# A change to a kernel

A Trainium2 kernel in raw Bass. Each change is traced through the code before it is run; then its result is given, and at the end why.

## The inputs

From the reference program:

~~~python
kernel_name = 'mk_gnn_ffn_d1_gnn_r8_2a9615'
~~~

The reference program's inputs, by name, type and shape:

~~~text
x: float32 [1250, 1024]
src: int32 [20000]
dst: int32 [20000]
edge_type_8: int32 [20000]
L0_gnn_weight: float32 [8, 1024, 1024]
L0_gnn_root: float32 [1024, 1024]
L0_gnn_bias: float32 [1024]
L0_gnn_w_gate: float32 [2048, 1024]
L0_gnn_b_gate: float32 [1024]
L0_ffn_weight: float32 [1024, 1024]
L0_ffn_gamma: float32 [1024]
L0_ffn_beta: float32 [1024]
~~~

## The kernel

This version passes the check below. Parts that the changes do not touch are left out, as marked.

~~~python
import contextlib
from contextlib import ExitStack
import concourse.bass as bass
from concourse import mybir
F32, F32R = mybir.dt.float32, mybir.dt.float32r
F16, BF16, I32 = mybir.dt.float16, mybir.dt.bfloat16, mybir.dt.int32
ALU = mybir.AluOpType
ACT = mybir.ActivationFunctionType
AX = mybir.AxisListType
P = 128
N, D, R, E = 1250, 1024, 8, 20000
TP = 125
NT = N // TP
KT = D // P
H = 512
NH = D // H
EC = E // TP
PAIRS = (E + NT * (2 * P - 1)) // (2 * P)
CH = 2 * PAIRS
AHEAD = 4
GS = 2 * AHEAD
CHX = CH + GS
STG = 4
NB = 5
LN_EPS = 1e-5
MAGIC = 1.5 * 2.0 ** 23
assert PAIRS % AHEAD == 0 and EC % NB == 0
def build(nc, x, src, dst, etype, wall, bias, bgate, wffn, gamma, beta, out):
    ctx = ExitStack()
    with ctx:
        def sb(name, shape, dt):
            return ctx.enter_context(nc.sbuf_tensor(name, shape, dt))
        def sem(name):
            return ctx.enter_context(nc.semaphore(name))
        y_dram = [nc.dram_tensor(f"y_dram{j}", [R * N, H], F32, kind="Internal").ap() for j in range(NH)]
        rz_dram = nc.dram_tensor("rz_dram", [2 * NH * N, H], F32, kind="Internal").ap()
        agg_dram = nc.dram_tensor("agg_dram", [N, H], F32, kind="Internal").ap()
        inv_dram = nc.dram_tensor("inv_dram", [P * NT * R, 1], F32, kind="Internal").ap()
        tern_dram = nc.dram_tensor("tern_dram", [KT * P, D], BF16, kind="Internal").ap()
        y2_dram = nc.dram_tensor("y2_dram", [N, D], F32, kind="Internal").ap()
        xn_dram = nc.dram_tensor("xn_dram", [N, D], F32, kind="Internal").ap()
        xt_hi = sb("xt_hi", [P, KT, N], F32R)
        xt_lo = sb("xt_lo", [P, KT, N], F32R)
        w_hi = sb("w_hi", [P, 2, KT, H], F32R)
        w_lo = sb("w_lo", [P, 2, KT, H], F32R)
        w_stage = sb("w_stage", [P, STG, H], F32)
        agg = sb("agg", [P, NT, H], F32)
        gath = sb("gath", [P, 6, H], F32)
# ... lines 49 to 58 left out
        ident_b = sb("ident_b", [P, P], BF16)
        idx_slot = sb("idx_slot", [P, AHEAD, 2, 2], I32)
        w_slot = sb("w_slot", [P, GS, 1], F32)
        mv = sb("mv", [P, NT, 2], F32)
# ... lines 63 to 65 left out
        def bank(name):
            return ctx.enter_context(nc.psum_tensor(name, [P, H], F32))
# ... lines 68 to 74 left out
        MB = len(mb)
        big = agg[:, :, :].rearrange("p t c -> p (t c)")
        gbig = gath[:, :, :].rearrange("p s c -> p (s c)")
        T = [big[:, i * D:(i + 1) * D] for i in range(5)]
        G = [gbig[:, i * D:(i + 1) * D] for i in range(3)]
        EV = evict[:, :, :].rearrange("p s c -> p (s c)")
# ... lines 81 to 103 left out
        part_out = sem("part_out")
        w_landed = [sem(f"w_landed{i}") for i in range(STG)]
        w_first = [sem(f"w_first{k}") for k in range(KT)]
        w_hi_done = sem("w_hi_done")
        w_lo_done = sem("w_lo_done")
        last_lo = sem("last_lo")
        y_ready = sem("y_ready")
# ... lines 111 to 117 left out
        scratch_free = sem("scratch_free")
        agg_set = sem("agg_set")
        agg_out = sem("agg_out")
        icopy = sem("icopy")
# ... lines 122 to 175 left out
        OHW = NB * (P + 2 * CH + CH + TP + 3 + NT * R)
        def batch_slot(s):
            at, res = s * OHW, []
            for w in (P, 2 * CH, CH, TP + 3, NT * R):
                res.append(big16[:, at:at + NB * w].rearrange("p (c w) -> p c w", c=NB))
                at += NB * w
            return res
        batches = [batch_slot(0), batch_slot(1)]
# ... lines 184 to 186 left out
        WS = w_stage[:, :, :].rearrange("p s c -> p (s c)")
        A = [G[0], G[1]]
# ... lines 189 to 196 left out
        E_ORDER = [NT - 2, NT - 1] + list(range(NT - 2))
# ... lines 198 to 200 left out
        XA = T + G + [X0, X1]
        TRANSPOSE_AT = {(0, 1): 1, (1, 5): 2, (2, 3): 3, (3, 3): 4, (4, 5): 5, (5, 1): 6, (5, 5): 7, (6, 1): 8, (6, 5): 9}
        LN_GROUPS = ((0, 2), (2, 5), (5, NT))
        first_stage = [w_stage[:, 2, :], w_stage[:, 3, :], evict[:, 0, :], evict[:, 1, :]] + [w_stage[:, k, :] for k in range(STG)]
        cntt, capt, base, delta_t, cap_i, tmp10 = (sm[:, 10 * i:10 * i + 10] for i in range(6))
        one_rstd = capt
# ... lines 207 to 217 left out
        f = lambda ap: ap.bitcast(F32)
        pairs_b1 = [0] + [2 if m % 4 == 3 and m < 32 else 1 for m in range(1, 4 * NT - 3)] + [0] * 3
        pairs_c1 = [0] * 2 + [3, 2] * (NT - 1)
        pairs_c2 = [3, 2] * (NT - 2) + [3] + [0] * 3
        assert 2 * sum(pairs_b1) == PAIRS and sum(pairs_c1) + sum(pairs_c2) == PAIRS
        LOOPS = (
            (0, 1, 2, None, None),
# ... lines 225 to 228 left out
        ROOT_R = 17
        def stored(u):
            return (u - 1 if isinstance(u, int) and u > ROOT_R else u) * NT
        def loop(eng, iters):
            return eng.Fori(0, iters) if iters > 1 else contextlib.nullcontext(0)
        def sorts(n, s, m):
            return n == 2 and s * NT + m < EC // NB // 2
        block = ctx.enter_context(nc.Block())
        def with_pairs(n, s, m):
            pairs = LOOPS[n][3]
            if pairs is None:
                return []
            at = sum(pairs[:s * NT + m])
            return range(at, at + pairs[s * NT + m])
        def with_chunks(n, s, m):
            pairs = with_pairs(n, s, m)
            if not pairs:
                return []
            first, last = 2 * pairs[0], 2 * (pairs[-1] + 1)
            if LOOPS[n][4] == 1:
                if len(pairs) == 2:
                    first -= 1
                elif last < 2 * sum(LOOPS[n][3]):
                    last -= 1
            return range(first, last)
        def places(count):
            return PLACES.get(count, [KT - 1 - (count - 1 - q) * 6 // count for q in range(count)])
        PLACES = {5: (2, 3, 5, 6, 7)}
        def before(n):
            return sum(lp[1] * sum(lp[3]) for lp in LOOPS[:n] if lp[3] and lp[4] == LOOPS[n][4])
        def lo_half(dve, n0, t):
            for h in range(2):
                dve.wait_ge(tr_hi, n0 + h + 1)
                dst3 = (xt_lo[:, 4 * h:4 * h + 4, t * TP:(t + 1) * TP])
                hi3 = f(xt_hi[:, 4 * h:4 * h + 4, t * TP:(t + 1) * TP])
                dve.tensor_tensor(dst3, tb[h][:, 0:4 * TP].rearrange("p (k n) -> p k n", k=4), hi3,
                                  ALU.subtract).then_inc(tr_lo, 1)
        @block.sync
        def _(sp):
            def load_w(g, k):
                sp.dma_start(w_stage[:, k % STG, :], wall[g * P:(g + 1) * P, :]).then_inc(w_landed[k % STG], 16)
            def load_x(t):
                sp.dma_start(XA[t][0:TP, :], rows(x, t)).then_inc(s_x[t], 16)
            def load_first(k):
                if k >= 6:
                    sp.wait_ge(w_lo_done, k - 5)
                sp.dma_start(first_stage[k], wall[k * P:(k + 1) * P, :]).then_inc(w_first[k], 16)
            for t in range(2):
# ... lines 277 to 284 left out
            for t in range(4, NT):
                load_x(t)
            for n, (first, iters, units, _, half) in enumerate(LOOPS):
                table, t0 = ((y_dram[0], 0), (y_dram[1], 8), (rz_dram, 16))[0 if first < 8 else 1 if first < 16 else 2]
                with loop(sp, iters) as i:
                    for s in range(units):
                        u = i * units + (first + s)
                        for m in range(NT):
                            if m < KT:
                                sp.wait_ge(w_lo_done, u * KT + (KT + m - STG + 1))
                                sp.dma_start(w_stage[:, m % STG, :], wall[bass.ds(u * (KT * P) + (KT + m) * P, P), :]
                                             ).then_inc(w_landed[m % STG], 16)
                            if n == 0 and s == 0 and m == 7:
                                sp.wait_ge(tr_lo, 2 * NT)
                                for a, t in ((src, ei[0]), (dst, ei[1]), (etype, ex[11].bitcast(I32))):
                                    sp.dma_start(t, a.rearrange("(p c) -> p c", p=TP)).then_inc(s_edges, 16)
                            if (n, s) != (4, 1):
                                sp.wait_ge(y_free, stored(u) + (m + 3))
                                sp.dma_start(table[bass.ds(i * (units * N) + ((first - t0 + s) * N + m * TP), TP), :],
                                             evict[0:TP, m % 2, :]).then_inc(y_stored[m % 2], 16)
                            if (n, s, m) == (5, 0, 4):
                                sp.wait_ge(u_summed, 16)
                                for t in range(2):
                                    sp.dma_start(U_left[t][0:TP, :], rz_dram[t * TP:(t + 1) * TP, :]).then_inc(ul_in, 16)
                            if (n, s) == (5, 1) and m >= 6:
                                sp.wait_ge(w_lo_done, 21 * KT + m - 6 - STG + 1)
                                load_w(21 * KT + m - 6, m - 6)
                            if (n, s, m) == (5, 1, 8):
                                sp.wait_ge(agg_added, 2 * PAIRS + MB)
                                for t in (2, 3):
                                    sp.dma_start(U_left[t][0:TP, :], rz_dram[t * TP:(t + 1) * TP, :]).then_inc(ul2_in, 16)
                                sp.dma_start(rz_dram[N:2 * N, :].rearrange("(t p) c -> p t c", p=TP), agg[0:TP, :, :]
                                             ).then_inc(ur_out, 16)
                            if n == 1 and s == 1 and m < KT:
                                sp.wait_ge(tern_c, m + 1)
                                sp.dma_start(tern_dram[m * P:(m + 1) * P, :], tern_out[m % 2]
                                             ).then_inc(tern_st[m % 2], 16)
            def load_u(t):
                sp.dma_start(A[t % 2][0:TP, :].rearrange("p (u c) -> p u c", u=2), rz_v[t * TP:(t + 1) * TP, 0:2, :]
                             ).then_inc(a_in[t % 2], 16)
            def load_xd(t):
                sp.dma_start(Xx[t % 2][0:TP, :], rows(x, t)).then_inc(x_in[t % 2], 16)
            def load_z(t):
                sp.dma_start(Zz[t % 2][0:TP, :].rearrange("p (u c) -> p u c", u=2), rz_v[t * TP:(t + 1) * TP, 2:4, :]
                             ).then_inc(z_in[t % 2], 16)
# ... lines 330 to 335 left out
            load_z(1)
            for k in range(STG, KT):
                sp.wait_ge(last_lo, k - STG + 1)
                load_w(21 * KT + k, k)
            for t in range(2, NT + 2):
# ... lines 341 to 372 left out
        def _(pe):
            def transpose_tile(src_tile, n0):
                for h in range(2):
                    if n0 + h >= 2:
                        pe.wait_ge(tr_lo, n0 + h - 1)
                    for q in range(4):
                        ins = pe.transpose(tb[h][:, q * TP:(q + 1) * TP],
                                           src_tile[0:TP, (4 * h + q) * P:(4 * h + q + 1) * P], ident[0:TP, 0:TP])
                    ins.then_inc(tr_ready, 1)
            def transpose_u(t):
                for h, part in enumerate((U_left[t][0:TP, :], agg[0:TP, t, :])):
                    pe.wait_ge(tr_lo, 2 * NT + 2 * t + h - 1)
                    for q in range(4):
                        ins = pe.transpose(tb[h][:, q * TP:(q + 1) * TP], part[:, q * P:(q + 1) * P], ident[0:TP, 0:TP])
                    ins.then_inc(tr_ready, 1)
            def ranks():
                w2 = 2 * EC
                pe.wait_ge(s_const, 7)
                pe.wait_ge(oh_tile, 1)
                for q in range(NT // 2):
                    for n, tri, m in ((2 * q, ones_b, P), (2 * q + 1, low_tri, TP)):
                        if n >= 2:
                            pe.wait_ge(rank_used, n - 1)
                        pe.matmul(ab[n % 2][0:m, 0:w2], tri[:, 0:m], oh_t[:, q * w2:(q + 1) * w2], start=True, stop=True
                                  ).then_inc(rank_ready, 1)
            def chunk(c, e, pair, b):
                pe.wait_ge(msg_lo_done, c + 1)
                if e == 0:
                    pe.wait_ge(agg_added, pair + 1)
                pe.matmul(mb[b][0:TP, :], onehot[:, e, 0:TP], msg_hi[:, e, :], start=e == 0, stop=False)
                pe.matmul(mb[b][0:TP, :], onehot[:, e, 0:TP], msg_lo[:, e, :], start=False, stop=e == 1
                          ).then_inc(agg_mm, 1)
            def sort_batch(b, s):
                ohl, rhs, _, ohlow, oh80 = batches[s]
                pe.wait_ge(oh_ready, b + 1)
                for c in range(NB):
                    end = c == NB - 1
                    pe.matmul(perm_b[:, 0:2 * CH], ohl[:, c, :], rhs[:, c, :], start=False, stop=end, skip_group_check=True)
                    ins = pe.matmul(cnt_b[0:TP, 0:NT * R], ohlow[:, c, 0:TP], oh80[:, c, :], start=False, stop=end,
                                    skip_group_check=True)
                ins.then_inc(oh_used, 1)
            def products(bank_j, s, k, m):
                xh, xl = xt_hi[:, k, m * TP:(m + 1) * TP], xt_lo[:, k, m * TP:(m + 1) * TP]
                o = bank_j[0:TP, :]
                pe.matmul(o, xh, w_hi[:, s, k, :], start=k == 0, stop=False)
                pe.matmul(o, xh, w_lo[:, s, k, :], start=False, stop=False)
                return pe.matmul(o, xl, w_hi[:, s, k, :], start=False, stop=k == KT - 1)
            pe.wait_ge(s_const, 5)
            for n, (first, iters, units, pairs, half) in enumerate(LOOPS):
                with loop(pe, iters) as i:
                    for s in range(units):
                        for m in range(NT):
                            u = i * units + (first + s)
                            if n == 0 and s == 0:
                                if m == 0:
                                    pe.wait_ge(xl_ready, 1)
                                    transpose_tile(XA[0], 0)
                                pe.wait_ge(tr_lo, 2 * (m + 1))
                            todo = [(i * (2 * sum(pairs)) + (2 * before(n) + c + half * CH), c % 2,
                                     i * sum(pairs) + (before(n) + c // 2 + half * PAIRS), (before(n) + c // 2) % MB)
                                    for c in with_chunks(n, s, m)]
                            if (n, s) == (4, 1) and m >= 2:
                                pe.wait_ge(root_added, m - 1)
                            elif (n, s) == (5, 0) and m < 2:
                                pe.wait_ge(root_added, NT - 1 + m)
                            else:
                                pe.wait_ge(y_free, stored(u) + (m + 1))
                            gaps = {}
                            for q in range(len(todo)):
                                gaps.setdefault(places(len(todo))[q], []).append(todo[q])
                            for k in range(KT):
                                if m == 0:
                                    pe.wait_ge(w_lo_done, u * KT + (k + 1))
                                ins = products(yb[m % 2], s % 2, k, m)
                                if k == KT - 1:
                                    ins.then_inc(y_ready, 1)
                                for c in gaps.get(k, []):
                                    chunk(*c)
                                if n == 0 and s == 0 and (m, k) in TRANSPOSE_AT:
                                    t = TRANSPOSE_AT[m, k]
                                    pe.wait_ge(xl_ready, t + 1)
                                    transpose_tile(XA[t], 2 * t)
                            if n == 0 and (s, m) == (1, 3):
                                ranks()
                            if n == 1 and s == 1 and m < KT:
                                pe.wait_ge(tern_ready, m + 1)
                                if m >= 2:
# ... lines 460 to 463 left out
                                ins.then_inc(tern_t, 1)
                            if n == 1 and (s, m) == (1, NT - 1):
                                z = idx_all[:, :, :].rearrange("p a c -> p (a c)").bitcast(F16)
                                pe.matmul(perm_b[:, 0:2 * CH], z[:, 0:P], z[:, 0:2 * CH], start=True, stop=True)
                                pe.matmul(cnt_b[0:TP, 0:NT * R], z[:, 0:TP], z[:, 0:NT * R], start=True, stop=True)
                            if sorts(n, s, m):
                                sort_batch(i * (EC // NB // 2) + (s * NT + m), m % 2)
                            if (n, s) == (5, 1) and m in (7, 8):
                                pe.wait_ge(ul_in, 32)
                                pe.wait_ge(agg_added, 2 * PAIRS + MB)
                                transpose_u(m - 7)
            def gate(t, j):
                pe.wait_ge(tr_lo, 2 * NT + 2 * (t + 1))
                if t >= 2:
                    pe.wait_ge(gate_taken, 2 * (t - 2) + j + 1)
                for k in range(KT):
                    if t == 0 and j == 0:
                        pe.wait_ge(w_lo_done, 20 * KT + k + 1)
                    elif t == 0:
                        pe.wait_ge(last_lo, k + 1)
                    ins = products(gb[t % 2][j], j, k, t)
                ins.then_inc(gate_ready[j], 1)
            def transpose_a(t):
                pe.wait_ge(a_in[t % 2], 16 * (t // 2))
                transpose_tile(A[t % 2], 2 * NT + 2 * t)
# ... lines 489 to 499 left out
            def transpose_q(t):
                pe.wait_ge(q_ready, t + 1)
                if t >= 2:
                    pe.wait_ge(qt_done, t - 1)
                else:
                    pe.wait_ge(tr_lo, 4 * NT)
                tbb = tb[t % 2][:, :].bitcast(BF16)
                for k in range(KT):
                    ins = pe.transpose(tbb[:, k * P:k * P + TP], Qb[t % 3][0:TP, k * P:(k + 1) * P], ident_b[0:TP, 0:TP])
                ins.then_inc(qt_ready, 1)
# ... lines 510 to 525 left out
        def _(act):
            def tr_half(n, t, h):
                act.wait_ge(tr_ready, n + 1)
                act.activation(xt_hi[:, 4 * h:4 * h + 4, t * TP:(t + 1) * TP],
                               tb[h][:, 0:4 * TP].rearrange("p (k n) -> p k n", k=4), ACT.Copy).then_inc(tr_hi, 1)
            def w_split_hi(landed, s, k):
                act.wait_ge(w_landed[k % STG], landed)
                act.activation(w_hi[:, s, k, :], w_stage[:, k % STG, :], ACT.Copy).then_inc(w_hi_done, 1)
            def first_hi(k):
                act.wait_ge(w_first[k], 16)
                act.activation(w_hi[:, 0, k, :], first_stage[k], ACT.Copy).then_inc(w_hi_done, 1)
            def sqrt_group(g):
                t0, t1 = LN_GROUPS[g]
                act.wait_ge(sd_ready, g + 1)
                act.activation(mv[0:TP, t0:t1, 1], mv[0:TP, t0:t1, 1], ACT.Sqrt).then_inc(sd_done, 1)
# ... lines 541 to 548 left out
            for k in range(6, KT):
                first_hi(k)
            for n, (first, iters, units, pairs, half) in enumerate(LOOPS):
                with loop(act, iters) as i:
                    for s in range(units):
                        u = i * units + (first + s)
                        for m in range(NT):
                            if n == 0 and s == 0:
                                for k in range(KT):
                                    if (m, k) in TRANSPOSE_AT:
# ... lines 559 to 561 left out
                                if m in (0, 3):
                                    sqrt_group(1 if m == 0 else 2)
                            def next_weights():
                                if 1 <= m <= KT:
                                    k = m - 1
                                    if k == 0 and first + s > 0:
                                        act.wait_ge(y_ready, u * NT)
                                    w_split_hi(u * 32 + 16 * (k // STG + 1), (s + 1) % 2, k)
                            if not with_pairs(n, s, m):
                                next_weights()
                            for p in with_pairs(n, s, m):
                                q = before(n) + p
                                for e in range(2):
                                    s6 = 2 * (q % AHEAD) + e
                                    landed = i * (16 * sum(pairs) // AHEAD) + 16 * (q // AHEAD + 1)
                                    act.wait_ge(g_landed[s6], landed + 16 * half * CHX // GS)
                                    if half == 0:
                                        act.wait_ge(gw_landed[s6], landed)
                                        scale = w_slot[:, s6, :]
                                    else:
                                        scale = w_all[:, bass.ds(i * (2 * sum(pairs)) + (2 * q + e), 1)]
                                    act.wait_ge(agg_mm, i * (2 * sum(pairs)) + (2 * q + e + half * CH + 1))
                                    act.activation(msg_hi[:, e, :], gslot[s6], ACT.Copy, scale=scale).then_inc(msg_hi_done, 1)
                                if p == with_pairs(n, s, m)[0]:
                                    next_weights()
                            if (n, s) != (4, 1):
                                act.wait_ge(y_ready, u * NT + (m + 1))
                                if n == 0 and s == 0 and m == 0:
                                    act.wait_ge(w_lo_done, 4)
                                if n > 0 or s > 0 or m > 1:
                                    act.wait_ge(y_stored[m % 2], stored(u) * 8 + 16 * (m // 2))
                                act.activation(evict[0:TP, m % 2, :], yb[m % 2][0:TP, :], ACT.Copy).then_inc(y_free, 1)
                            if (n, s) == (5, 1) and m in (7, 8):
                                for h in range(2):
                                    tr_half(2 * NT + 2 * (m - 7) + h, m - 7, h)
                            if n == 1 and s == 1 and m < KT:
                                act.wait_ge(tern_t, m + 1)
                                if m >= 2:
# ... lines 600 to 602 left out
            def tanh_u(t):
                s = t % 2
                if t >= 2:
                    act.wait_ge(y2_ready, 2 * (t - 1))
                    act.wait_ge(a_in[s], 16 * (t // 2))
                    act.activation(Rr[s][0:TP, :], A[s][0:TP, :], ACT.Tanh).then_inc(th_done, 1)
                else:
                    act.wait_ge(ur_out, 16)
                    for h, part in enumerate((U_left[t][0:TP, :], agg[0:TP, t, :])):
                        ins = act.activation(Rr[s][0:TP, h * H:(h + 1) * H], part, ACT.Tanh)
                    ins.then_inc(th_done, 1)
            def norm_x(t):
                s = t % 2
                act.wait_ge(th_done, t + 1)
                act.wait_ge(x_in[s], 16 * (t // 2 + 1))
                act.wait_ge(s_nm, 1)
                act.activation(A[s][0:TP, :], Xx[s][0:TP, :], ACT.Identity, bias=nmean[0:TP, t:t + 1],
                               scale=mv[0:TP, t, 1:2])
                act.activation(Xx[s][0:TP, :], Xx[s][0:TP, :], ACT.Identity, bias=nmean[0:TP, t:t + 1],
                               scale=one_rstd[0:TP, t:t + 1]).then_inc(xl2_ready, 1)
# ... lines 623 to 629 left out
            for k in range(KT):
                w_split_hi(16 * (20 * 2 + k // STG + 1), 1, k)
            norm_x(1)
            for t in range(NT):
# ... lines 634 to 653 left out
        def _(dve):
            steps = [0]
            def done(ins):
                steps[0] += 1
                ins.then_inc(s_dve, 1)
                dve.wait_ge(s_dve, steps[0])
            dve.sem_inc(agg_added, MB)
            def row_stats(tile, mean_var, wait=True):
                for h in range(2):
                    done(dve.bn_stats(stats[0:TP, h, :], tile[:, h * H:(h + 1) * H]))
                done(dve.bn_aggr(mean_var, stats[0:TP, 0:2, :].rearrange("p a b -> p (a b)")))
            def normalise(t):
                dve.tensor_scalar(XA[t][0:TP, :], XA[t][0:TP, :], mv[0:TP, t, 0:1], mv[0:TP, t, 1:2], ALU.subtract, ALU.mult
                                  ).then_inc(xl_ready, 1)
            def statistics(t):
                dve.wait_ge(s_x[t], 16)
                row_stats(XA[t][0:TP, :], mv[0:TP, t, :])
            def roots(g):
                t0, t1 = LN_GROUPS[g]
                dve.tensor_scalar(mv[0:TP, t0:t1, 1], mv[0:TP, t0:t1, 1], LN_EPS, None, ALU.add).then_inc(sd_ready, 1)
                dve.wait_ge(sd_done, g + 1)
                done(dve.reciprocal(mv[0:TP, t0:t1, 1], mv[0:TP, t0:t1, 1]))
                for t in range(t0, t1):
                    normalise(t)
            def split_x(t):
                lo_half(dve, 2 * t, t)
            for t in range(2):
                statistics(t)
            roots(0)
            for step, ts in ((split_x, (0, 1)), (statistics, (2, 3, 4)), (roots, (1,)), (split_x, (2,)), (statistics, (5, 6)),
                             (split_x, (3,)), (statistics, (7, 8)), (split_x, (4,)), (statistics, (9,)), (roots, (2,)),
                             (split_x, range(5, NT))):
                for t in ts:
                    step(t)
            dve.wait_ge(s_edges, 48)
            done(dve.tensor_copy(srcf, ei[0]))
# ... lines 690 to 715 left out
            dve.wait_ge(rank_used, NT)
            done(dve.tensor_tensor(rankV, rankV, cumT[0:TP, :], ALU.subtract))
            done(dve.memset(cumI, 0.0))
            done(dve.tensor_tensor_scan(cumI, cumI, cumT, 0.0, ALU.add, ALU.add))
# ... lines 720 to 722 left out
            done(dve.tensor_copy(cntt[:, 0:1], tmp10[:, 0:1]))
            done(dve.tensor_tensor(cntt[:, 1:NT], tmp10[:, 1:NT], tmp10[:, 0:NT - 1], ALU.subtract))
            done(dve.tensor_scalar(cap_i.bitcast(I32), cntt, float(2 * P - 1), None, ALU.add))
            done(dve.tensor_scalar(cap_i.bitcast(I32), cap_i.bitcast(I32), -2 * P, None, ALU.bitwise_and))
            done(dve.tensor_copy(capt, cap_i.bitcast(I32)))
            done(dve.memset(base, 0.0))
            done(dve.tensor_tensor_scan(base, base, capt, 0.0, ALU.add, ALU.add))
            done(dve.tensor_tensor(base, base, capt, ALU.subtract))
            done(dve.tensor_tensor(delta_t, base, tmp10, ALU.subtract))
            done(dve.tensor_tensor(delta_t, delta_t, cntt, ALU.add))
            v3 = rankV.rearrange("p (t c) -> p t c", t=NT)
# ... lines 734 to 758 left out
            for o in range(KT):
                dve.wait_ge(s_wf[o % 2], 16 * (KT // 2 + o // 2 + 1))
                w = T[o % 2]
                done(dve.tensor_scalar(G2b, w, nthr, None, ALU.is_lt))
                dve.scalar_tensor_tensor(tern_v[o], w, thr, G2b, ALU.is_gt, ALU.subtract).then_inc(tern_ready, 1)
                dve.wait_ge(tern_ready, o + 1)
                done(dve.scalar_tensor_tensor(G2b, w, 1.0, tern_v[o], ALU.mult, ALU.mult, accum_out=asum[:, o:o + 1]))
                dve.scalar_tensor_tensor(G2b, tern_v[o], 1.0, tern_v[o], ALU.mult, ALU.mult,
                                         accum_out=asum[:, KT + o:KT + o + 1]).then_inc(wf_used, 1)
                dve.wait_ge(wf_used, KT + o + 1)
            done(dve.tensor_reduce(tot_s, asum[:, 0:KT], AX.X, ALU.add))
            dve.tensor_reduce(tot_n, asum[:, KT:2 * KT], AX.X, ALU.add).then_inc(part_in, 1)
            for q in range(2):
                dve.wait_ge(tern_st[q], 16 * KT // 2)
            dve.sem_inc(oh_used, 2)
            def bc(ap, w):
                return ap.unsqueeze(2).to_broadcast([TP, NB, w])
            def io(w):
                return iota[0:TP, 0:w].unsqueeze(1).to_broadcast([TP, NB, w])
            with dve.Fori(0, 2) as i:
                for b20 in range(EC // NB // 2):
                    b = i * (EC // NB // 2) + b20
                    ohl, rhs, eq, ohlow, oh80 = batches[b20 % 2]
                    cols = lambda ap: ap[:, bass.ds(b * NB, NB)]
                    dve.wait_ge(oh_used, b + 1)
                    dve.tensor_tensor(eq, io(CH), bc(cols(pcf), CH), ALU.is_equal).then_inc(eq_ready, 1)
                    dve.tensor_tensor(ohl, io(P), bc(cols(plf), P), ALU.is_equal)
                    dve.tensor_tensor(ohlow, io(P), bc(cols(lowf), P), ALU.is_equal)
                    dve.tensor_tensor(oh80, io(NT * R), bc(cols(k80), NT * R), ALU.is_equal)
                    dve.wait_ge(eq_ready, b + 1)
                    dve.tensor_tensor(rhs[:, :, 0:CH], eq, bc(cols(srcf), CH), ALU.mult)
                    dve.tensor_tensor(rhs[:, :, CH:2 * CH], eq, bc(cols(bfld), CH), ALU.mult).then_inc(oh_ready, 1)
            dve.wait_ge(oh_used, EC // NB + 2)
            sv = big[:, 0:4 * CH].rearrange("p (a c) -> p a c", a=4)
            tabs = big[:, 2048:2048 + NT * R]
            tabs2 = big[:, 2560:2560 + CH]
            ti = sv[:, 2, :].bitcast(I32)
            tj = sv[:, 3, :].bitcast(I32)
            done(dve.memset(tabs, 0.0))
            done(dve.tensor_scalar(tabs[0:TP, :], cnt_b[0:TP, 0:NT * R], 1.0, None, ALU.max))
            dve.reciprocal(tabs[0:TP, :], tabs[0:TP, :]).then_inc(idx_ready, 1)
            done(dve.tensor_scalar(ti, perm_b[:, CH:2 * CH], -1.0, None, ALU.add))
            done(dve.tensor_scalar(tj, ti, P - 1, None, ALU.bitwise_and))
            low = tabs2
            done(dve.tensor_copy(low, tj))
            done(dve.tensor_scalar(tj, ti, 7, None, ALU.arith_shift_right))
            done(dve.tensor_copy(sv[:, 0, :], tj))
            done(dve.tensor_scalar(sv[:, 0, :], sv[:, 0, :], 0.0, None, ALU.max))
            done(dve.scalar_tensor_tensor(idx_all[:, 0, 0:CH], sv[:, 0, :], float(N), perm_b[:, 0:CH], ALU.mult, ALU.add))
            done(dve.scalar_tensor_tensor(sv[:, 1, :], low, float(NT * R), sv[:, 0, :], ALU.mult, ALU.add))
            done(dve.tensor_tensor(idx_all[:, 1, 0:CH], sv[:, 1, :], low_s[:, 0:CH], ALU.add))
            dve.tensor_copy(low_s[:, 0:CH], low).then_inc(idx_ready, 1)
            def split(c, at, half):
                e, s6, n = at % 2, at % GS, c + half * CH
                factor = w_slot[:, s6, :] if half == 0 else w_all[:, bass.ds(c, 1)]
                dve.wait_ge(agg_mm, n + 1)
                dve.tensor_scalar(onehot[:, e, 0:TP], iota[:, 0:TP], low_s[:, bass.ds(c, 1)], None, ALU.is_equal)
                dve.wait_ge(msg_hi_done, n + 1)
                dve.scalar_tensor_tensor(msg_lo[:, e, :], gslot[s6], factor, f(msg_hi[:, e, :]),
                                         ALU.mult, ALU.subtract).then_inc(msg_lo_done, 1)
                if half == 0:
                    dve.tensor_copy(w_all[:, bass.ds(c, 1)], w_slot[:, s6, :]).then_inc(w_kept, 1)
            def add(p, at, half):
                v = dve.value_load(tile_i[0:1, bass.ds(p, 1)], min_val=0, max_val=NT - 1)
                dve.wait_ge(agg_mm, 2 * p + (2 * half * PAIRS + 4))
                dve.wait_ge(agg_added, p + (half * PAIRS + MB))
                acc = agg[0:TP, bass.ds(v, 1), :]
                dve.tensor_tensor(acc, acc, mb[at % MB][0:TP, :].unsqueeze(1), ALU.add).then_inc(agg_added, 1)
            def edges(first, last, half):
                def step(p, at):
                    for e in range(2):
                        split(2 * p + (2 + e), 2 * at + 2 + e, half)
                    add(p, at, half)
                n = (last - first - (last == PAIRS)) // AHEAD
                if n > 1:
                    with dve.Fori(0, n) as i:
                        for j in range(AHEAD):
                            step(i * AHEAD + (first + j), first + j)
                    first += n * AHEAD
                for p in range(first, last):
                    if p + 1 < PAIRS:
                        step(p, p)
                    else:
                        add(p, p, half)
            dve.wait_ge(idx_ready, 2)
            for half in range(NH):
                split(0, 0, half)
                split(1, 1, half)
                dve.wait_ge(agg_set, 16 * (half + 1))
                if half == 0:
                    edges(0, PAIRS, 0)
                    continue
                at = sum(pairs_c1[:NT])
                edges(0, at, 1)
                for m in range(NT):
                    edges(at, at + pairs_c1[NT + m], 1)
                    at += pairs_c1[NT + m]
                    dve.wait_ge(y_ready, ROOT_R * NT + m + 1)
                    dve.wait_ge(agg_added, PAIRS + at + MB)
                    dve.tensor_tensor(agg[0:TP, m, :], yb[m % 2][0:TP, :], agg[0:TP, m, :], ALU.add).then_inc(root_added, 1)
                    dve.wait_ge(root_added, m + 1)
                edges(at, PAIRS, 1)
            done(dve.tensor_tensor(nmean[0:TP, :], mv[0:TP, :, 0], mv[0:TP, :, 1], ALU.mult))
            done(dve.tensor_scalar(one_rstd[0:TP, :], mv[0:TP, :, 1], 1.0, None, ALU.add))
            dve.tensor_scalar(nmean[0:TP, :], nmean[0:TP, :], -1.0, None, ALU.mult).then_inc(s_nm, 1)
            for t in range(4):
                lo_half(dve, 2 * NT + 2 * t, t)
            for k in range(KT):
                dve.wait_ge(w_hi_done, 21 * KT + k + 1)
                dve.tensor_tensor(w_lo[:, 1, k, :], w_stage[:, k % STG, :], f(w_hi[:, 1, k, :]), ALU.subtract).then_inc(last_lo, 1)
            mvt = sm[0:TP, 2:4]
            for t in range(NT):
                s = t % 2
                r, z, xn = (b[s][0:TP, :] for b in (Rr, Zz, Xn))
                dve.wait_ge(base_ready, t + 1)
                for j in range(NH):
                    zj, rj = (b[:, j * H:(j + 1) * H] for b in (z, r))
                    dve.wait_ge(gate_ready[j], t + 1)
                    dve.tensor_tensor(rj, gb[t % 2][j][0:TP, :], rj, ALU.mult).then_inc(gate_taken, 1)
                    dve.wait_ge(gate_taken, 2 * t + j + 1)
                    dve.tensor_tensor(zj, zj, rj, ALU.add).then_inc(y2_ready, 1)
                    dve.wait_ge(y2_ready, 2 * t + j + 1)
                    done(dve.bn_stats(stats[0:TP, j, :], zj))
                done(dve.bn_aggr(mvt, stats[0:TP, 0:2, :].rearrange("p a b -> p (a b)")))
                done(dve.tensor_scalar(sm[0:TP, 1:2], mvt[:, 1:2], LN_EPS, LN_EPS, ALU.add, ALU.mult))
                dve.tensor_tensor(sm[0:TP, 0:1], sm[0:TP, 1:2], mvt[:, 1:2], ALU.add).then_inc(sd_ready, 1)
                if t >= 2:
                    dve.wait_ge(xn_out[s], 16 * (t // 2))
                else:
                    dve.wait_ge(s_bc, 32)
                dve.scalar_tensor_tensor(xn, z, mvt[:, 0:1], X0[0:TP, :], ALU.subtract, ALU.mult).then_inc(n_ready, 1)
                dve.wait_ge(sd_done, len(LN_GROUPS) + t + 1)
                done(dve.reciprocal(sm[0:TP, 0:1], sm[0:TP, 0:1]))
                dve.wait_ge(n_ready, t + 1)
                dve.scalar_tensor_tensor(xn, xn, sm[0:TP, 0:1], X1[0:TP, :], ALU.mult, ALU.add).then_inc(xn_ready, 1)
                dve.wait_ge(xn_ready, t + 1)
                dve.tensor_reduce(amax[0:TP, t:t + 1], xn, AX.X, ALU.max, apply_absolute_value=True).then_inc(xn_maxed, 1)
                if 2 <= t < NT - 2:
                    lo_half(dve, 2 * NT + 2 * (t + 2), t + 2)
            dve.wait_ge(xn_maxed, NT)
            dve.tensor_reduce(gmx[0:TP, :], amax[0:TP, :], AX.X, ALU.max).then_inc(gm_in, 1)
            dve.wait_ge(part_out, 2)
            done(dve.tensor_scalar(tot_n, psums[:, 1:2], 1.0, None, ALU.max))
            done(dve.reciprocal(tot_n, tot_n))
            done(dve.tensor_tensor(alpha, psums[:, 0:1], tot_n, ALU.mult))
            dve.wait_ge(gm_out, 1)
            done(dve.tensor_scalar(gms[0:TP, :], gms[0:TP, :], 1e-8, 1.0 / 127.0, ALU.max, ALU.mult))
            done(dve.reciprocal(qinv[0:TP, :], gms[0:TP, :]))
            done(dve.tensor_tensor(outscale[0:TP, :], gms[0:TP, :], alpha[0:TP, :], ALU.mult))
            for t in range(NT + 2):
                if t < NT:
                    a = Xe[t][0:TP, :]
                    if t >= 2:
# ... lines 912 to 933 left out
        def _(pool):
# ... lines 935 to 945 left out
            def w_split_lo(done_hi, s, k):
                pool.wait_ge(w_hi_done, done_hi)
                pool.tensor_tensor(w_lo[:, s, k, :], w_stage[:, k % STG, :], f(w_hi[:, s, k, :]), ALU.subtract
                                   ).then_inc(w_lo_done, 1)
            for k in range(KT):
                pool.wait_ge(w_hi_done, k + 1)
                pool.tensor_tensor(w_lo[:, 0, k, :], first_stage[k], f(w_hi[:, 0, k, :]), ALU.subtract).then_inc(w_lo_done, 1)
            def triangles():
                pool.wait_ge(tr_lo, 2 * NT)
                pool.memset(ones_b, 1.0)
                pool.memset(low_tri, 1.0).then_inc(s_const, 1)
                pool.wait_ge(s_const, 6)
                pool.affine_select(out=low_tri, in_=low_tri, compare_op=ALU.is_gt, fill=0.0, base=0,
                                   pattern=[[1, 128]], channel_multiplier=-1).then_inc(s_const, 1)
            def load_ffn(o):
                if o >= 2:
                    pool.wait_ge(wf_used, o - 1)
                if o >= KT:
                    pool.wait_ge(scratch_free, 1)
                pool.dma_start(T[o % 2], wffn[(o % KT) * P:(o % KT + 1) * P, :]).then_inc(s_wf[o % 2], 16)
            def part_sum(n):
                pool.wait_ge(part_in, n + 1)
                pool.partition_all_reduce(psums[:, 0:2], both, P, bass.bass_isa.ReduceOp.add).then_inc(part_out, 1)
            def gather_pair(p, r3, half):
                pool.tensor_copy(idx_slot[:, r3, 0:2 - half, :], idx_all[:, 0:2 - half, bass.ds(p * 2, 2)]).then_inc(icopy, 1)
                pool.wait_ge(icopy, p + (half * CHX // 2 + 1))
                pool.sem_inc(icopy_seen, 1)
                for e in range(2):
                    s6 = 2 * r3 + e
                    if half == 0:
                        pool.indirect_dma_start(out=w_slot[:, s6, :], out_offset=None, in_=inv_dram,
                                                in_offset=bass.IndirectOffsetOnAxis(ap=idx_slot[:, r3, 1, e:e + 1], axis=0)
                                                ).then_inc(gw_landed[s6], 16)
                    pool.indirect_dma_start(out=gslot[s6], out_offset=None, in_=y_dram[half],
                                            in_offset=bass.IndirectOffsetOnAxis(ap=idx_slot[:, r3, 0, e:e + 1], axis=0)
                                            ).then_inc(g_landed[s6], 16)
            def set_agg(half):
                pool.dma_start(agg[0:TP, :, :], bias[half * H:(half + 1) * H].unsqueeze(0).unsqueeze(0).to_broadcast([TP, NT, H])
                               ).then_inc(agg_set, 16)
            for n, (first, iters, units, pairs, half) in enumerate(LOOPS):
                if n == 3:
                    pool.wait_ge(idx_ready, 1)
                    pool.dma_start(inv_dram.rearrange("(p c) o -> p (c o)", p=P), big[:, 2048:2048 + NT * R]).then_inc(s_inv, 16)
                    pool.wait_ge(s_inv, 16)
                    pool.wait_ge(idx_ready, 2)
                    set_agg(0)
                if n == 4:
                    pool.wait_ge(agg_added, PAIRS + MB)
                    pool.dma_start(agg_dram.rearrange("(t p) c -> p t c", p=TP), agg[0:TP, :, :]).then_inc(agg_out, 16)
                    pool.wait_ge(agg_out, 16)
                    set_agg(1)
                    pool.wait_ge(w_kept, CH)
                    for q in range(GS):
                        pool.wait_ge(g_landed[q], 16 * CHX // GS)
                        pool.wait_ge(gw_landed[q], 16 * CHX // GS)
                if n in (3, 4):
                    for q in range(2):
                        pool.wait_ge(y_stored[q], 16 * (half + 1) * R * NT // 2)
                    for p in range(AHEAD):
                        gather_pair(p, p, half)
                with loop(pool, iters) as i:
                    for s in range(units):
                        u = i * units + (first + s)
                        for m in range(NT):
                            for p in with_pairs(n, s, m):
                                q = before(n) + p
                                if half == 1 and q + AHEAD >= PAIRS:
                                    continue
                                pool.wait_ge(msg_lo_done, i * (2 * sum(pairs)) + (2 * (q + 1) + half * CH))
                                if half == 0:
                                    pool.wait_ge(w_kept, i * (2 * sum(pairs)) + 2 * (q + 1))
                                gather_pair(i * sum(pairs) + (q + AHEAD), q % AHEAD, half)
                            if 1 <= m <= KT:
                                w_split_lo(u * KT + (KT + m), (s + 1) % 2, m - 1)
                            if (n, s, m) == (4, 1, 2):
                                for q in range(2):
                                    pool.wait_ge(y_stored[q], 16 * ROOT_R * NT // 2)
                                pool.dma_start(rz_dram[0:N, :], agg_dram, accum_op=ALU.add, max_dma_last_dim=4 * H
                                               ).then_inc(u_summed, 16)
                            if n == 0 and s == 0 and m == 7:
                                triangles()
                            if n == 0 and s == 0 and 6 <= m:
                                load_ffn(2 * m - 12)
                                load_ffn(2 * m - 11)
                            if n == 0 and (s, m) == (1, 2):
                                part_sum(0)
                            if n == 1 and s == 0 and m < KT:
                                load_ffn(KT + m)
                            if n == 1 and (s, m) == (1, NT - 1):
                                part_sum(1)
            for q in range(2):
                pool.wait_ge(y_stored[q], 8 * stored(20))
            pool.dma_start(EV[0:TP, :], bgate.unsqueeze(0).to_broadcast([TP, D])).then_inc(s_bg, 16)
            for t in range(NT):
                s = t % 2
                a, xx, r, z = (b[s][0:TP, :] for b in (A, Xx, Rr, Zz))
                pool.wait_ge(xl2_ready, t + 1)
                pool.tensor_tensor(r, r, a, ALU.subtract)
                if t == 0:
                    pool.wait_ge(s_bg, 16)
                pool.wait_ge(z_in[s], 16 * (t // 2 + 1))
                pool.tensor_tensor(z, z, EV[0:TP, :], ALU.add).then_inc(base_step, 1)
                pool.wait_ge(base_step, 2 * t + 1)
                pool.tensor_tensor(z, z, r, ALU.mult).then_inc(base_step, 1)
                pool.wait_ge(base_step, 2 * t + 2)
                pool.tensor_tensor(z, z, xx, ALU.add).then_inc(base_ready, 1)
                if t == 0:
                    pool.wait_ge(agg_added, 2 * PAIRS + MB)
                    pool.wait_ge(th_done, 2)
                    pool.wait_ge(tr_ready, 2 * NT + 8)
                    for ap, dest in ((gamma, X0), (beta, X1)):
                        pool.dma_start(dest[0:TP, :], ap.unsqueeze(0).to_broadcast([TP, D])).then_inc(s_bc, 16)
            pool.wait_ge(gm_in, 1)
            pool.partition_all_reduce(gms[0:TP, :], gmx[0:TP, :], TP, bass.bass_isa.ReduceOp.max).then_inc(gm_out, 1)
def kernel(**inputs):
    import numpy as np
    from concourse import bacc
    from concourse.bass_utils import run_bass_kernel_spmd
    a = {k: np.asarray(v) for k, v in inputs.items()}
    rel, root, wg = a["L0_gnn_weight"], a["L0_gnn_root"], a["L0_gnn_w_gate"]
    mats = [(rel[r], j) for j in range(NH) for r in range(R)]
    mats += [(m, j) for m in (root, wg[D:], wg[:D]) for j in range(NH)]
    wall = np.concatenate([m[:, j * H:(j + 1) * H] for m, j in mats], axis=0)
    arrays = {
        "x": a["x"], "src": a["src"], "dst": a["dst"], "edge_type": a["edge_type_8"], "weights": wall,
        "bias": a["L0_gnn_bias"], "b_gate": a["L0_gnn_b_gate"], "ffn_weight": a["L0_ffn_weight"],
        "ffn_gamma": a["L0_ffn_gamma"], "ffn_beta": a["L0_ffn_beta"],
    }
    arrays = {k: np.ascontiguousarray(v) for k, v in arrays.items()}
    nc = bacc.Bacc("TRN2", target_bir_lowering=False, num_devices=1)
    args = [nc.dram_tensor(f"in_{k}", v.shape, mybir.dt.from_np(v.dtype), kind="ExternalInput").ap()
            for k, v in arrays.items()]
    args.append(nc.dram_tensor("out_y", (N, D), F32, kind="ExternalOutput").ap())
# ... lines 1079 to 1082 left out
~~~

## The check

Each version is built for the chip and then run in the instruction-level simulator with its race detector on. The run must end, and the outputs must be finite and agree with the reference within bounds. A version can fail by a data race, a semaphore race, a deadlock, NaN or inf, wrong values, a read of memory that it has not written, or a refusal by the build. The simulator fills memory that was never written with NaN and refuses most reads of bytes that still belong to an earlier tile.

## Change 1, to the kernel above

~~~diff
--- before.py
+++ after.py
@@ -824,30 +824,49 @@
                 dve.wait_ge(agg_added, p + (half * PAIRS + MB))
                 acc = agg[0:TP, bass.ds(v, 1), :]
                 dve.tensor_tensor(acc, acc, mb[at % MB][0:TP, :].unsqueeze(1), ALU.add).then_inc(agg_added, 1)
+            def step(p, at, half):
+                for e in range(2):
+                    split(2 * p + (2 + e), 2 * at + 2 + e, half)
+                add(p, at, half)
             def edges(first, last, half):
-                def step(p, at):
-                    for e in range(2):
-                        split(2 * p + (2 + e), 2 * at + 2 + e, half)
-                    add(p, at, half)
                 n = (last - first - (last == PAIRS)) // AHEAD
                 if n > 1:
                     with dve.Fori(0, n) as i:
                         for j in range(AHEAD):
-                            step(i * AHEAD + (first + j), first + j)
+                            step(i * AHEAD + (first + j), first + j, half)
                     first += n * AHEAD
                 for p in range(first, last):
                     if p + 1 < PAIRS:
-                        step(p, p)
+                        step(p, p, half)
                     else:
                         add(p, p, half)
             dve.wait_ge(idx_ready, 2)
             for half in range(NH):
-                split(0, 0, half)
-                split(1, 1, half)
-                dve.wait_ge(agg_set, 16 * (half + 1))
                 if half == 0:
-                    edges(0, PAIRS, 0)
+                    first, iters, units, pairs, _ = LOOPS[3]
+                    with dve.Fori(0, iters) as i:
+                        for s in range(units):
+                            for m in range(NT):
+                                for p in with_pairs(3, s, m):
+                                    c = 2 * (i * sum(pairs) + p)
+                                    if p == 0:
+                                        split(c, 0, 0)
+                                        split(c + 1, 1, 0)
+                                        dve.wait_ge(agg_set, 16)
+                                    if p + 1 < sum(pairs):
+                                        step(i * sum(pairs) + p, p, 0)
+                                    else:
+                                        add(i * sum(pairs) + p, p, 0)
+                                if 1 <= m <= KT:
+                                    g = (i * units + (first + s)) * KT + (KT + m)
+                                    dve.wait_ge(w_hi_done, g)
+                                    dve.wait_ge(w_lo_done, g - 1)
+                                    dve.tensor_tensor(w_lo[:, (s + 1) % 2, m - 1, :], w_stage[:, (m - 1) % STG, :],
+                                                      f(w_hi[:, (s + 1) % 2, m - 1, :]), ALU.subtract).then_inc(w_lo_done, 1)
                     continue
+                split(0, 0, 1)
+                split(1, 1, 1)
+                dve.wait_ge(agg_set, 32)
                 at = sum(pairs_c1[:NT])
                 edges(0, at, 1)
                 for m in range(NT):
@@ -1015,7 +1034,8 @@
                                 if half == 0:
                                     pool.wait_ge(w_kept, i * (2 * sum(pairs)) + 2 * (q + 1))
                                 gather_pair(i * sum(pairs) + (q + AHEAD), q % AHEAD, half)
-                            if 1 <= m <= KT:
+                            if 1 <= m <= KT and n != 3:
+                                pool.wait_ge(w_lo_done, u * KT + (KT + m - 1))
                                 w_split_lo(u * KT + (KT + m), (s + 1) % 2, m - 1)
                             if (n, s, m) == (4, 1, 2):
                                 for q in range(2):
~~~

### Trace

1. Hunks in order.
   - `step` moves out of `edges` and gains `half`. Its body is unchanged.
   - For half 0, `edges(0, PAIRS, 0)` becomes a loop over `LOOPS[3]`. It contains the splits, steps and adds, and adds a DVE `tensor_tensor` into `w_lo[:, (s + 1) % 2, m - 1, :]` from `w_stage` and `w_hi`. It waits on `w_hi_done` and `w_lo_done`, and increments `w_lo_done`.
   - For half 1, the two splits and the wait become literals: `split(0, 0, 1)`, `split(1, 1, 1)`, `agg_set` 32.
   - Pool skips `w_split_lo` at `n == 3`, and elsewhere first waits on `w_lo_done`.

2. Names. `for step, ts in (...)` earlier in the DVE function binds `step`; the new `def step` rebinds it after that loop, and the printed later uses are calls. `first`, `iters`, `units`, `pairs` become locals of the DVE function, while `edges` has its own `first` parameter and `with_pairs` its own `pairs`. The new `step` calls `split` and `add`, both defined above it. `f` is the outer bitcast, already used in `split`. No name breaks.

3. Shape of `LOOPS[3]` (its row is left out). PAIRS = 22550 // 256 = 88 and CH = 176. `pairs_b1` has 1 + 36 + 3 = 40 entries, which is four units of NT = 10. Its sum is 36 + 8 = 44 (the doubles are at 3, 7, ..., 31), and `assert 2 * sum(pairs_b1) == PAIRS` fits iters 2. The `R * NT` store counts and `table` choice put units 8 to 15 here, half 0.

4. Pair coverage. With i = 0, p = 0 at (0, 1): split 0 and 1, wait `agg_set` 16, then step 0, which splits 2 and 3 and adds 0. A middle trip, p = 20, splits 42 and 43, then adds 20. The last, p = 43 at (s, m) = (3, 6): `p + 1 < sum(pairs)` is false, so only add 43. With i = 1, p = 0: c = 88, split 88 and 89, then step 44. At the end, add 87 with no lookahead. Every chunk 0..175 is split once and every pair added once.

5. Are slots and banks right at i = 1? `split(c, 0, 0)` with c = 88 uses slot 0, and Pool's `gather_pair` put pair 44 in ring slot 44 % 4 = 0, so it matches. The bank is `mb[p % MB]`, and PE uses `(before(n) + c // 2) % MB` with the in-loop c, so the same p. The old loop of AHEAD = 4 steps already made MB divide 4, and 44 is a multiple of 4, so the rotation across the iteration boundary is also intact.

6. Values of `w_lo_done`. First weights give 8; units 0..7 give 64 more from Pool, total 72. DVE at u = 8, m = 1 has g = 8*8 + 9 = 73: it waits `w_hi_done` 73 and `w_lo_done` 72, then makes 73. A middle trip, u = 11, m = 5: g = 101, waits 100. Last, u = 15, m = 8: g = 136. Pool at u = 16, m = 1 waits 16*8 + 8 + 0 = 136, then makes 137. At u = 0, m = 1 Pool waits 8, its own earlier count. At u = 19, m = 8 the count reaches 168, which `gate` asks for at k = 7. No gap, no overlap.

7. Can a wait be met by different increments, now that two engines raise one semaphore? Each increment is preceded by a wait for the exact count before it, at both handovers (72 and 136) too. The increments form one chain, so value v always means the same split. This is what the added Pool wait secures.

8. Data around the new write. `w_hi` is written by ACT, then `w_hi_done`; DVE waits g. ACT waited `w_landed` before that, so `w_stage` is landed too. Old `w_lo` in that slot was read by PE for unit u - 1: ACT at k == 0 waits `y_ready, u * NT`, and DVE's write follows `w_hi_done` from after it. SP reloads the stage only after `w_lo_done, u * KT + (KT + m - STG + 1)`, which follows DVE's read. PE waits `w_lo_done` before reading. All of these hazards close through semaphores.

9. Operand legality. The three operands are SBUF, start at partition 0, and have 128 partitions; the two inputs share a quadrant, so the hang rule for two SBUF inputs in different quadrants does not bite. DVE already does the same form with `w_lo[:, 1, k, :]`.

10. Deadlock: DVE is now in the weight path and the edge path. What does DVE at (s, m) need before its split of weights k = m - 1? Step p splits pair p + 1, so it needs `msg_hi` of p + 1, which ACT makes at m + 1. ACT gets there after `next_weights` at m, `y_ready` of m and evict of m. Does any of these need DVE's w_lo of k = m - 1?
    - SP's load at index j waits for w_lo of k = j - 4. ACT's `next_weights` at m needs load j = m - 1, hence w_lo of k = m - 5, made by DVE at m - 4. That is earlier.
    - The evict at m needs the store of m - 2 by SP, which comes behind load m - 2 and so w_lo of k = m - 6. Earlier.
    - PE at m needs `y_free` of m - 2, and chunk messages made by DVE at the pair before. Earlier.
    Every dependency points backwards.

11. Unit boundary. PE at (s + 1, 0) needs all eight w_lo. DVE at m = 8 first does its step, which needs ACT's message at (s, 9); that needs PE's m = 8 and ACT's evict 8, not the next unit. Then k = 7 is split. At m = 9 the step needs ACT at (s + 1, 0), which comes after evict (s, 9) and needs nothing of the next unit. So PE is fed.

12. Iteration boundary. After add 43 at (3, 6), DVE splits k = 6 and 7 at m = 7 and 8 with no pairs in between. ACT makes those w_hi without edge work. PE then runs unit 12, m = 0. At (0, 1) ACT makes `msg_hi` 88 and 89, DVE splits them, and PE's chunk 88 proceeds. Had the lookahead for pair 44 stayed inside step 43, DVE would have waited at (3, 6) for ACT at (0, 1) of unit 12, which needs w_lo that DVE had not yet made. The guard `p + 1 < sum(pairs)` removes exactly that cycle.

13. Double pairs, such as m = 3: ACT makes message p, then `next_weights`, then message p + 1; DVE's first step waits for message p + 1, the second for ACT at m = 4. Same direction as step 10. Pool's gathers wait `msg_lo_done` 2(q + 1), which are splits from earlier steps. With Pool free of weights it only moves sooner.

14. Start and exit. DVE begins n = 3 after `idx_ready`; the work before it needs `oh_used` from PE at n = 2 and nothing from unit 9. Pool's `set_agg(0)` needs only `idx_ready`. On exit, Pool at n == 4 waits `agg_added` and `y_stored` directly, so the removed `w_hi_done` waits protected nothing further. Half 1 has the same values as before (32 = 16 * 2).

15. Build. The loop body holds 44 `value_load`s instead of 4; half 1 already unrolls some 68 in straight code, so short-lived values are released there. Register expressions in waits and `bass.ds` have forms already used, apart from `g - 1`, a subtraction on an expression. The Trainium skill does not say how registers are bounded, so a small risk stays.

16. Weighing. No fault follows from the printed lines. The riskiest access is the DVE write of `w_lo`, closed by `dve.wait_ge(w_hi_done, g)` together with ACT's `y_ready` wait; the riskiest ordering is the iteration seam, closed by the `p + 1 < sum(pairs)` branch. The version is expected to pass, with a refusal over registers or a missed cycle as the remaining doubt.

Verdict before the run: it passes the check (chance of passing: 85 in 100).

### Result

The version passed the check.

## Why change 1 passed

A near version deadlocked:

~~~text
DeadlockException: Deadlock detected!
simulate(): machine quiescent with 12 timeline(s) still parked — deadlock:
  Core 0: ACT waits for PE, PE waits for PL, PL waits for DVE, DVE waits for ACT.
  The program has branches, so an instruction said to be still to come may never run.
  Core 0: ACT is stuck at I-8566 (RegisterAlu, just before kernel.py:593): y_ready (Sem147) is 120 and must be >= 121. PE I-3794 (Matmult, kernel.py:419) adds 1 on each pass of its loop, and PE is stuck in that loop at I-3780; 79 more instructions would add to it.
[cut]
~~~

From that version to this one:

~~~diff
--- before.py
+++ after.py
@@ -843,7 +843,4 @@
             dve.wait_ge(idx_ready, 2)
             for half in range(NH):
-                split(0, 0, half)
-                split(1, 1, half)
-                dve.wait_ge(agg_set, 16 * (half + 1))
                 if half == 0:
                     first, iters, units, pairs, _ = LOOPS[3]
@@ -852,5 +849,13 @@
                             for m in range(NT):
                                 for p in with_pairs(3, s, m):
-                                    step(i * sum(pairs) + p, p, 0)
+                                    c = 2 * (i * sum(pairs) + p)
+                                    if p == 0:
+                                        split(c, 0, 0)
+                                        split(c + 1, 1, 0)
+                                        dve.wait_ge(agg_set, 16)
+                                    if p + 1 < sum(pairs):
+                                        step(i * sum(pairs) + p, p, 0)
+                                    else:
+                                        add(i * sum(pairs) + p, p, 0)
                                 if 1 <= m <= KT:
                                     g = (i * units + (first + s)) * KT + (KT + m)
@@ -860,4 +865,7 @@
                                                       f(w_hi[:, (s + 1) % 2, m - 1, :]), ALU.subtract).then_inc(w_lo_done, 1)
                     continue
+                split(0, 0, 1)
+                split(1, 1, 1)
+                dve.wait_ge(agg_set, 32)
                 at = sum(pairs_c1[:NT])
                 edges(0, at, 1)
~~~

The weakest place is the seam between the two passes of the `LOOPS[3]` loop. DVE now makes `w_lo` for units 9 to 16 and also runs a lookahead `split` in each `step`. The guard `if p + 1 < sum(pairs)` makes pair 43, at (s, m) = (3, 6), a bare `add`. DVE can then finish k = 5, 6 and 7 of unit 12, and `if p == 0` splits chunks 88 and 89 in the next pass.

The near version called `step` there unconditionally. Chunk 88 needs `msg_hi_done` 89, which ACT raises at (0, 1) of unit 12, after its eviction at m = 0. The message has ACT stuck on `y_ready` 121, which is 12 * 10 + 1: that eviction. PE likely stops at k = 5, where it needs `w_lo_done` 102, while DVE has raised it only to 101. ACT, PE and DVE thus wait in a ring.

The message, as far as it is printed, routes the ring through Pool without naming a semaphore for that link. Likely it counts Pool's later `w_lo_done` increments as PE's supplier, with Pool held by a DVE count.

The deciding rule comes from the code: each engine runs in order, so DVE must not wait for work of the next unit before it has produced that unit's weights.

On a chip. No chip run of this version is shown, and a pass in the simulator leaves that open.

The trace in hindsight. The forecast was right. Step 12 decided it: it found the seam cycle that the near run then showed.

Step 15 is false: "half 1 already unrolls some 68 in straight code". `edges(0, 20, 1)` loops, the ten middle calls add 25 straight pairs, and the last call loops from 45 and leaves 85 to 87. That is 28 straight, plus 4 in each of two loop bodies.

Step 14 is false: "`set_agg(0)` needs only `idx_ready`". Pool also waits `s_inv` 16 before it.

Step 7 is too wide: "Each increment is preceded by a wait for the exact count before it". The first eight, in Pool's opening `for k in range(KT)` loop, wait only for `w_hi_done`. They come from Pool alone and in order, so the chain still holds.

The pass settles the register and `g - 1` doubts for this build. Step 3 rested on the left-out `LOOPS[3]` row; the value 121 agrees with units 8 to 15 in two passes of four.

To carry over. When work for the next unit moves onto an engine that also runs a lookahead, trace the last item of a loop pass: its lookahead must not wait for an engine that is itself waiting for the moved work.
